# Attention pass, sync-engine schedule: edge-weight rows prefetched ahead of use, MLP feature loads and stores spread inside the trip, and the round boundaries that guard the DRAM weight buffer

A Trainium2 kernel in raw Bass, reviewed for correctness before it was run.

## The reference

~~~python
import numpy as np
import jax
import jax.numpy as jnp
def _softmax(x, axis=-1):
    return jax.nn.softmax(x, axis=axis)
def _gelu(x):
    return jax.nn.gelu(x, approximate=True)
def _silu(x):
    return jax.nn.silu(x)
def _sigmoid(x):
    return jax.nn.sigmoid(x)
def _layernorm(x, axis=-1, eps=1e-05):
    m = jnp.mean(x, axis=axis, keepdims=True)
    v = jnp.var(x, axis=axis, keepdims=True)
    return (x - m) / jnp.sqrt(v + eps)
def _scatter_add(tgt, idx, src, axis=0):
    return tgt.at[idx].add(src)
def _segment_sum(src, seg, n):
    return jax.ops.segment_sum(src, seg, n)
kernel_name = 'mk_gnn_resnorm_d4_gnn_r8_e02cb1'
def setup_inputs(seed: int=0):
    np.random.seed(seed)
    _w = jnp.asarray
    def _rec_inputs():
        import jax
        import jax.numpy as jnp
        _gk = jax.random.key(seed)
        x = -0.000202 + 1 * jax.random.normal(jax.random.fold_in(_gk, 1), (6250, 128), jnp.float32)
        _s = jax.random.randint(jax.random.fold_in(_gk, 2), (100000,), 0, 6250, jnp.int32)
        _d = jax.random.randint(jax.random.fold_in(_gk, 3), (100000,), 0, 6250, jnp.int32)
        _loop = jnp.arange(6250, dtype=jnp.int32)
        src = jnp.concatenate([_s, _d, _loop])
        dst = jnp.concatenate([_d, _s, _loop])
        _o = jnp.argsort(dst, stable=True)
        src = src[_o]
        dst = dst[_o]
        edge_attr_10 = jax.random.uniform(jax.random.fold_in(_gk, 12), (206250, 10), jnp.float32, 0.0, 1)
        edge_attr_32 = 0.000189758 + 1.00013 * jax.random.normal(jax.random.fold_in(_gk, 13), (206250, 32), jnp.float32)
        edge_attr_4 = 0.00121237 + 1.00026 * jax.random.normal(jax.random.fold_in(_gk, 14), (206250, 4), jnp.float32)
        edge_attr_64 = -8.16379e-05 + 0.999858 * jax.random.normal(jax.random.fold_in(_gk, 15), (206250, 64), jnp.float32)
        edge_weight = jax.random.uniform(jax.random.fold_in(_gk, 17), (206250,), jnp.float32, 0.0, 1)
        node_vec1 = jax.random.uniform(jax.random.fold_in(_gk, 18), (6250, 1), jnp.float32, 0.0, 1)
        return (x, src, dst, edge_attr_10, edge_attr_32, edge_attr_4, edge_attr_64, edge_weight, node_vec1)
    x, src, dst, edge_attr_10, edge_attr_32, edge_attr_4, edge_attr_64, edge_weight, node_vec1 = _rec_inputs()
    def _L0_gnn_setup():
        import jax, jax.numpy as jnp
        import numpy as np
        N = 6250
        E = 100000
        IN_F = 128
        OUT_F = 128
        NEG_SLOPE = 0.2
        EPS = 1e-10
        key = jax.random.key(seed)
        k1, k2, k3, k4 = jax.random.split(key, 4)
        h = jax.random.normal(k1, (N, IN_F), dtype=jnp.float32)
        edge_index = jax.random.randint(k2, (2, E), 0, N, dtype=jnp.int32)
        W = jax.random.normal(k3, (OUT_F, IN_F), dtype=jnp.float32) * (1.0 / np.sqrt(IN_F))
        lim = 1.414 * np.sqrt(6.0 / (2 * OUT_F + 1))
        a = jax.random.uniform(k4, (2 * OUT_F, 1), dtype=jnp.float32, minval=-lim, maxval=lim)
        return {'h': h, 'edge_index': edge_index, 'W': W, 'a': a}
    _L0_gnn_all = _L0_gnn_setup()
    _L0_gnn_in = {k: v for k, v in _L0_gnn_all.items() if k in ('W', 'a')}
    del _L0_gnn_all
    def _L1_gnn_setup():
        import jax, jax.numpy as jnp
        import numpy as np
        N_NODES = 6250
        N_EDGES = 100000
        D = 128
        LN_EPS = 1e-05
        key = jax.random.key(seed)
        ks = jax.random.split(key, 6)
        x = jax.random.normal(ks[0], (N_NODES, D), dtype=jnp.float32)
        edge_index = jax.random.randint(ks[1], (2, N_EDGES), 0, N_NODES, dtype=jnp.int32)
        agg_W = jax.random.normal(ks[2], (D, D), dtype=jnp.float32) / np.sqrt(D)
        agg_b = jnp.zeros((D,), dtype=jnp.float32)
        W = jax.random.normal(ks[3], (2 * D, D), dtype=jnp.float32) / np.sqrt(2 * D)
        b = jnp.zeros((D,), dtype=jnp.float32)
        gamma = jnp.ones((D,), dtype=jnp.float32)
        beta = jnp.zeros((D,), dtype=jnp.float32)
        return {'x': x, 'edge_index': edge_index, 'agg_W': agg_W, 'agg_b': agg_b, 'W': W, 'b': b, 'gamma': gamma, 'beta': beta}
    _L1_gnn_all = _L1_gnn_setup()
    _L1_gnn_in = {k: v for k, v in _L1_gnn_all.items() if k in ('agg_W', 'agg_b', 'W', 'b', 'gamma', 'beta')}
    del _L1_gnn_all
    def _L2_gnn_setup():
        import jax, jax.numpy as jnp
        import numpy as np
        N, E, MUL = (6250, 50000, 32)
        SQ3 = float(np.sqrt(3.0))
        key = jax.random.key(seed)
        ks = jax.random.split(key, 16)
        rn = lambda k, s: jax.random.normal(k, s, dtype=jnp.float32)
        return {'x': rn(ks[0], (N, 4 * MUL)), 'node_attr': jnp.ones((N, 1), jnp.float32), 'edge_src': jax.random.randint(ks[1], (E,), 0, N), 'edge_dst': jax.random.randint(ks[2], (E,), 0, N), 'edge_sh': rn(ks[3], (E, 4)), 'edge_scalars': jax.random.uniform(ks[4], (E, 10), dtype=jnp.float32), 'W_fc1': rn(ks[5], (10, 100)), 'W_fc2': rn(ks[6], (100, 4 * MUL)), 'W_sc0': rn(ks[7], (MUL, MUL)), 'W_sc1': rn(ks[8], (MUL, MUL)), 'W_l1_0': rn(ks[9], (MUL, MUL)), 'W_l1_1': rn(ks[10], (MUL, MUL)), 'W_l2_0': rn(ks[11], (2 * MUL, MUL)), 'W_l2_1': rn(ks[12], (2 * MUL, MUL)), 'W_alpha': rn(ks[13], (2 * MUL, 1))}
    _L2_gnn_all = _L2_gnn_setup()
    _L2_gnn_in = {k: v for k, v in _L2_gnn_all.items() if k in ('W_fc1', 'W_fc2', 'W_sc0', 'W_sc1', 'W_l1_0', 'W_l1_1', 'W_l2_0', 'W_l2_1', 'W_alpha')}
    del _L2_gnn_all
    def _L3_gnn_setup():
        import jax, jax.numpy as jnp
        import numpy as np
        N_NODES = 12500
        N_EDGES = 200000
        D = 128
        H = 8
        HD = D // H
        RAD_IN, SPH_IN, HID = (64, 32, 256)
        AVG_NUM_NEIGHBORS = 16.0
        def _mlp(x, w0, b0, w1, b1):
            return jax.nn.silu(x @ w0 + b0) @ w1 + b1
        key = jax.random.key(seed)
        ks = jax.random.split(key, 16)
        def glorot(k, shape):
            fan_in, fan_out = (shape[0], shape[1])
            s = jnp.sqrt(2.0 / (fan_in + fan_out))
            return jax.random.normal(k, shape, dtype=jnp.float32) * s
        return {'node_feats': jax.random.normal(ks[0], (N_NODES, D), dtype=jnp.float32), 'edge_feats': jax.random.normal(ks[1], (N_EDGES, RAD_IN), dtype=jnp.float32), 'chi_scalar': jax.random.normal(ks[2], (N_EDGES, SPH_IN), dtype=jnp.float32), 'cutoffs': jax.random.uniform(ks[3], (N_EDGES,), dtype=jnp.float32), 'senders': jax.random.randint(ks[4], (N_EDGES,), 0, N_NODES, dtype=jnp.int32), 'receivers': jax.random.randint(ks[5], (N_EDGES,), 0, N_NODES, dtype=jnp.int32), 'rad_w0': glorot(ks[6], (RAD_IN, HID)), 'rad_b0': jnp.zeros((HID,), jnp.float32), 'rad_w1': glorot(ks[7], (HID, D)), 'rad_b1': jnp.zeros((D,), jnp.float32), 'sph_w0': glorot(ks[8], (SPH_IN, HID)), 'sph_b0': jnp.zeros((HID,), jnp.float32), 'sph_w1': glorot(ks[9], (HID, D)), 'sph_b1': jnp.zeros((D,), jnp.float32), 'wq': glorot(ks[10], (D, D)), 'wk': glorot(ks[11], (D, D)), 'wv': glorot(ks[12], (D, D))}
    _L3_gnn_all = _L3_gnn_setup()
    _L3_gnn_in = {k: v for k, v in _L3_gnn_all.items() if k in ('rad_w0', 'rad_b0', 'rad_w1', 'rad_b1', 'sph_w0', 'sph_b0', 'sph_w1', 'sph_b1', 'wq', 'wk', 'wv')}
    del _L3_gnn_all
    return {'x': x, 'src': src, 'dst': dst, 'edge_attr_10': edge_attr_10, 'edge_attr_32': edge_attr_32, 'edge_attr_4': edge_attr_4, 'edge_attr_64': edge_attr_64, 'edge_weight': edge_weight, 'node_vec1': node_vec1, 'L0_gnn_W': _L0_gnn_in['W'], 'L0_gnn_a': _L0_gnn_in['a'], 'L1_gnn_agg_W': _L1_gnn_in['agg_W'], 'L1_gnn_agg_b': _L1_gnn_in['agg_b'], 'L1_gnn_W': _L1_gnn_in['W'], 'L1_gnn_b': _L1_gnn_in['b'], 'L1_gnn_gamma': _L1_gnn_in['gamma'], 'L1_gnn_beta': _L1_gnn_in['beta'], 'L2_gnn_W_fc1': _L2_gnn_in['W_fc1'], 'L2_gnn_W_fc2': _L2_gnn_in['W_fc2'], 'L2_gnn_W_sc0': _L2_gnn_in['W_sc0'], 'L2_gnn_W_sc1': _L2_gnn_in['W_sc1'], 'L2_gnn_W_l1_0': _L2_gnn_in['W_l1_0'], 'L2_gnn_W_l1_1': _L2_gnn_in['W_l1_1'], 'L2_gnn_W_l2_0': _L2_gnn_in['W_l2_0'], 'L2_gnn_W_l2_1': _L2_gnn_in['W_l2_1'], 'L2_gnn_W_alpha': _L2_gnn_in['W_alpha'], 'L3_gnn_rad_w0': _L3_gnn_in['rad_w0'], 'L3_gnn_rad_b0': _L3_gnn_in['rad_b0'], 'L3_gnn_rad_w1': _L3_gnn_in['rad_w1'], 'L3_gnn_rad_b1': _L3_gnn_in['rad_b1'], 'L3_gnn_sph_w0': _L3_gnn_in['sph_w0'], 'L3_gnn_sph_b0': _L3_gnn_in['sph_b0'], 'L3_gnn_sph_w1': _L3_gnn_in['sph_w1'], 'L3_gnn_sph_b1': _L3_gnn_in['sph_b1'], 'L3_gnn_wq': _L3_gnn_in['wq'], 'L3_gnn_wk': _L3_gnn_in['wk'], 'L3_gnn_wv': _L3_gnn_in['wv']}
def reference(x, src, dst, edge_attr_10, edge_attr_32, edge_attr_4, edge_attr_64, edge_weight, node_vec1, L0_gnn_W, L0_gnn_a, L1_gnn_agg_W, L1_gnn_agg_b, L1_gnn_W, L1_gnn_b, L1_gnn_gamma, L1_gnn_beta, L2_gnn_W_fc1, L2_gnn_W_fc2, L2_gnn_W_sc0, L2_gnn_W_sc1, L2_gnn_W_l1_0, L2_gnn_W_l1_1, L2_gnn_W_l2_0, L2_gnn_W_l2_1, L2_gnn_W_alpha, L3_gnn_rad_w0, L3_gnn_rad_b0, L3_gnn_rad_w1, L3_gnn_rad_b1, L3_gnn_sph_w0, L3_gnn_sph_b0, L3_gnn_sph_w1, L3_gnn_sph_b1, L3_gnn_wq, L3_gnn_wk, L3_gnn_wv):
    import jax
    import jax.numpy as jnp
    def _L0_gnn_ref(h, edge_index, W, a):
        import jax, jax.numpy as jnp
        import numpy as np
        N = 6250
        E = 100000
        IN_F = 128
        OUT_F = 128
        NEG_SLOPE = 0.2
        EPS = 1e-10
        Wh = h @ W.T
        rows = edge_index[0]
        cols = edge_index[1]
        a1 = a[:OUT_F, 0]
        a2 = a[OUT_F:, 0]
        s1 = Wh @ a1
        s2 = Wh @ a2
        e = jax.nn.leaky_relu(s1[rows] + s2[cols], negative_slope=NEG_SLOPE)
        e = e - jnp.max(e)
        exp_e = jnp.exp(e)
        sum_exp = jax.ops.segment_sum(exp_e, rows, num_segments=N)
        alpha = exp_e / (sum_exp[rows] + EPS)
        h_prime = jax.ops.segment_sum(alpha[:, None] * Wh[cols], rows, num_segments=N)
        return jax.nn.elu(h_prime)
    def _L1_gnn_ref(x, edge_index, agg_W, agg_b, W, b, gamma, beta):
        import jax, jax.numpy as jnp
        import numpy as np
        N_NODES = 6250
        N_EDGES = 100000
        D = 128
        LN_EPS = 1e-05
        row, col = (edge_index[0], edge_index[1])
        num_nodes = x.shape[0]
        nbr_sum = jax.ops.segment_sum(x[row], col, num_segments=num_nodes)
        deg = jax.ops.segment_sum(jnp.ones_like(col, dtype=x.dtype), col, num_segments=num_nodes)
        deg = jnp.clip(deg, 1.0)
        aggregated = nbr_sum / deg[:, None]
        agg_features = aggregated @ agg_W + agg_b
        combined = jnp.concatenate([x, agg_features], axis=-1)
        out = jax.nn.relu(combined @ W + b)
        mu = jnp.mean(out, axis=-1, keepdims=True)
        var = jnp.var(out, axis=-1, keepdims=True)
        out = (out - mu) * jax.lax.rsqrt(var + LN_EPS) * gamma + beta
        return out
    def _L2_gnn_ref(x, node_attr, edge_src, edge_dst, edge_sh, edge_scalars, W_fc1, W_fc2, W_sc0, W_sc1, W_l1_0, W_l1_1, W_l2_0, W_l2_1, W_alpha):
        import jax, jax.numpy as jnp
        import numpy as np
        N, E, MUL = (6250, 50000, 32)
        SQ3 = float(np.sqrt(3.0))
        n = x.shape[0]
        x0 = x[:, :MUL]
        x1 = x[:, MUL:].reshape(n, MUL, 3)
        a = node_attr
        inv = 1.0 / np.sqrt(MUL)
        inv2 = 1.0 / np.sqrt(2 * MUL)
        sc0 = x0 @ W_sc0 * inv * a
        sc1 = jnp.einsum('nuc,uv->nvc', x1, W_sc1) * inv * a[:, :, None]
        sc = jnp.concatenate([sc0, sc1.reshape(n, 3 * MUL)], axis=1)
        y0 = x0 @ W_l1_0 * inv * a
        y1 = jnp.einsum('nuc,uv->nvc', x1, W_l1_1) * inv * a[:, :, None]
        h = jax.nn.silu(edge_scalars @ W_fc1 / np.sqrt(10.0))
        w = h @ W_fc2 / np.sqrt(100.0)
        w00, w11 = (w[:, :MUL], w[:, MUL:2 * MUL])
        w01, w10 = (w[:, 2 * MUL:3 * MUL], w[:, 3 * MUL:])
        x0e = y0[edge_src]
        x1e = y1[edge_src]
        sh0 = edge_sh[:, :1]
        sh1 = edge_sh[:, 1:4]
        m00 = w00 * x0e * sh0
        m11 = w11 * jnp.einsum('euc,ec->eu', x1e, sh1) / SQ3
        m01 = w01[:, :, None] * x0e[:, :, None] * sh1[:, None, :]
        m10 = w10[:, :, None] * x1e * sh0[:, :, None]
        edge_feat = jnp.concatenate([m00, m11, m01.reshape(-1, 3 * MUL), m10.reshape(-1, 3 * MUL)], axis=1)
        sums = jax.ops.segment_sum(edge_feat, edge_dst, num_segments=n)
        cnt = jax.ops.segment_sum(jnp.ones((edge_feat.shape[0],), x.dtype), edge_dst, num_segments=n)
        mean = sums / jnp.maximum(cnt, 1.0)[:, None]
        mid0 = mean[:, :2 * MUL]
        mid1 = mean[:, 2 * MUL:].reshape(n, 2 * MUL, 3)
        alpha = mid0 @ W_alpha * inv2 * a
        c0 = mid0 @ W_l2_0 * inv2 * a
        c1 = jnp.einsum('nuc,uv->nvc', mid1, W_l2_1) * inv2 * a[:, :, None]
        conv = jnp.concatenate([c0, c1.reshape(n, 3 * MUL)], axis=1)
        return sc + alpha * conv
    def _L3_gnn_ref(node_feats, edge_feats, chi_scalar, cutoffs, senders, receivers, rad_w0, rad_b0, rad_w1, rad_b1, sph_w0, sph_b0, sph_w1, sph_b1, wq, wk, wv):
        import jax, jax.numpy as jnp
        import numpy as np
        N_NODES = 12500
        N_EDGES = 200000
        D = 128
        H = 8
        HD = D // H
        RAD_IN, SPH_IN, HID = (64, 32, 256)
        AVG_NUM_NEIGHBORS = 16.0
        def _mlp(x, w0, b0, w1, b1):
            return jax.nn.silu(x @ w0 + b0) @ w1 + b1
        n_nodes = node_feats.shape[0]
        w_ij = _mlp(edge_feats, rad_w0, rad_b0, rad_w1, rad_b1)
        w_ij = w_ij + _mlp(chi_scalar, sph_w0, sph_b0, sph_w1, sph_b1)
        w_ij = w_ij.reshape(-1, H, HD)
        q = (node_feats @ wq).reshape(-1, H, HD)[receivers]
        k = (node_feats @ wk).reshape(-1, H, HD)[senders]
        alpha = (q * w_ij * k).sum(axis=-1) / jnp.sqrt(jnp.float32(HD))
        alpha = alpha * cutoffs[:, None]
        v = (node_feats @ wv).reshape(-1, H, HD)[senders]
        out = jax.ops.segment_sum(alpha[..., None] * v, receivers, num_segments=n_nodes) / AVG_NUM_NEIGHBORS
        return out.reshape(n_nodes, D)
    edge_index = jnp.stack([src, dst])
    x = _layernorm(x + _L0_gnn_ref(x, edge_index, L0_gnn_W, L0_gnn_a), axis=-1)
    x = _layernorm(x + _L1_gnn_ref(x, edge_index, L1_gnn_agg_W, L1_gnn_agg_b, L1_gnn_W, L1_gnn_b, L1_gnn_gamma, L1_gnn_beta), axis=-1)
    x = _layernorm(x + _L2_gnn_ref(x, node_vec1, src, dst, edge_attr_4, edge_attr_10, L2_gnn_W_fc1, L2_gnn_W_fc2, L2_gnn_W_sc0, L2_gnn_W_sc1, L2_gnn_W_l1_0, L2_gnn_W_l1_1, L2_gnn_W_l2_0, L2_gnn_W_l2_1, L2_gnn_W_alpha), axis=-1)
    x = _layernorm(x + _L3_gnn_ref(x, edge_attr_64, edge_attr_32, edge_weight, src, dst, L3_gnn_rad_w0, L3_gnn_rad_b0, L3_gnn_rad_w1, L3_gnn_rad_b1, L3_gnn_sph_w0, L3_gnn_sph_b0, L3_gnn_sph_w1, L3_gnn_sph_b1, L3_gnn_wq, L3_gnn_wk, L3_gnn_wv), axis=-1)
    return x
_drawn_inputs = setup_inputs
def setup_inputs(seed=0):
    import zlib
    import numpy as np
    out = dict(_drawn_inputs(seed))
    spreads = {'L1_gnn_agg_b': (0.0, 0.1),
     'L1_gnn_b': (0.0, 0.1),
     'L1_gnn_gamma': (1.0, 0.2),
     'L1_gnn_beta': (0.0, 0.1),
     'L3_gnn_rad_b0': (0.0, 0.499),
     'L3_gnn_rad_b1': (0.0, 0.376),
     'L3_gnn_sph_b0': (0.0, 0.556),
     'L3_gnn_sph_b1': (0.0, 0.392)}
    factors = {'edge_attr_10': 8.0,
     'edge_attr_4': 8.0,
     'L2_gnn_W_fc1': 8.0,
     'L2_gnn_W_fc2': 8.0,
     'L2_gnn_W_l1_0': 8.0,
     'L2_gnn_W_l1_1': 8.0,
     'L2_gnn_W_l2_0': 8.0,
     'L2_gnn_W_l2_1': 8.0,
     'L2_gnn_W_alpha': 8.0}
    for name, (base, spread) in spreads.items():
        noise = np.random.default_rng([zlib.crc32(name.encode()), seed]).standard_normal(out[name].shape)
        drawn = base * np.exp(spread * noise) if base else spread * noise
        out[name] = jnp.asarray(drawn.astype(out[name].dtype))
    for name, factor in factors.items():
        out[name] = (out[name] * factor).astype(out[name].dtype)
    return out
~~~

## The kernel before

This version passed the check below.

Parts that the change does not touch are left out, as marked.

~~~python
from contextlib import ExitStack
import concourse.bass as bass
import numpy as np
from concourse import mybir
f32 = mybir.dt.float32
bf16 = mybir.dt.bfloat16
i32 = mybir.dt.int32
f16 = mybir.dt.float16
ALU = mybir.AluOpType
ACT = mybir.ActivationFunctionType
AX = mybir.AxisListType
P = 128
N = 6250
E = 206250
D = 128
NW = -(-N // P)
NP = NW * P
PAD = NP - 1
T = 4
GE = T * P
S = 4
NI = -(-E // (S * GE))
NG = NI * S
NT = NG * T
EP = NT * P
EA = EP + S * GE
R = 7
NB = NW // R
MUL = 32
HEADS, HD = 8, 16
HID = 256
SG = 8
NSG = NT // SG
KW = 16
NK = NP // KW
CW = NP // 8
T0 = 5
VB = 8
UB = 3
COUNT_PAIR0, COUNT_PAIR1 = {0: 0, 3: 1, 5: 2}, {1: 0, 4: 1, 6: 2}
COUNT_HALF0, COUNT_HALF1 = {2: 0, 5: 1, 7: 2}, {3: 0, 5: 1, 7: 2}
FP = NT // 16
U_CONV = UB * (NK // VB)
N_CONV = 61
U_ATT = U_CONV + N_CONV
LN_EPS = 1e-5
SOFT_EPS = 1e-10
# ... lines 48 to 66 left out
class RowNorm:
    def __init__(self, nc, st, name):
        self.parts = st.enter_context(nc.sbuf_tensor(f"{name}_parts", [P, 2, R, 6], f32))
        self.mean_var = st.enter_context(nc.sbuf_tensor(f"{name}_mean_var", [P, 2, R, 2], f32))
        self.var_ready = nc.alloc_semaphore(f"{name}_var_ready")
        self.root_ready = nc.alloc_semaphore(f"{name}_root_ready")
# ... lines 73 to 106 left out
class EdgeCounts:
    def __init__(self, nc, st):
        def sb(name, shape, dt=f32):
            return st.enter_context(nc.sbuf_tensor(f"count_{name}", shape, dt))
# ... lines 111 to 120 left out
        self.ps = st.enter_context(nc.psum_tensor("count_ps", [P, 2, 2, 512], f32))
# ... lines 122 to 183 left out
def count_take(nc, act, c, i, v):
    k, b = VB * i + v, v % 2
    ps = c.ps[:, b, :, 0:CW // 2]
    act.wait_ge(c.counted, 2 + k + 1)
    act.wait_ge(c.stored[v % 4], 16 * (2 * i + v // 4 + 1))
    nc.scalar.activation(c.counts[:, v % 4].rearrange("p (h c) -> p h c", h=2), ps, ACT.Copy).then_inc(c.copied, 1)
    act.wait_ge(c.measured, k + 1)
    nc.scalar.activation(c.gaps[:, b].rearrange("p (h c) -> p h c", h=2), ps, ACT.Relu, scale=-1e30, bias=c.big[:]).then_inc(c.gap_done, 1)
def count_edges(nc, at, mlp, c_dram):
    with ExitStack() as st:
        c = EdgeCounts(nc, st)
        mlp.psum(nc, st, "count")
        with nc.Block() as block:
            @block.sync
            def _(sp):
                def body(i, first):
                    u = UB * i
                    for v in range(VB):
# ... lines 202 to 206 left out
                        if v in (1, 4, 6):
                            mlp.load_next(sp, u + v // 2 - (v > 1))
                        sp.wait_ge(c.copied, k + 1)
                        sp.dma_start(c_dram[bass.ds(k * P, P), :], c.counts[:, v % 4]).then_inc(c.stored[v % 4], 16)
                for s in range(4):
                    sp.sem_inc(c.stored[s], 16)
                body(0, True)
                with sp.Fori(1, NK // VB) as i:
                    body(i, False)
                mlp.store(sp, UB * (NK // VB) - 1)
                for s in range(4):
                    sp.wait_ge(c.stored[s], 16 * (2 * (NK // VB) + 1))
                mlp.stored(sp, UB * (NK // VB) - 1)
            @block.tensor
            def _(pe):
# ... lines 222 to 247 left out
            def _(dve):
# ... lines 249 to 253 left out
                def body(i, first):
                    for v in range(VB):
# ... lines 256 to 260 left out
                        if v > 1:
                            count_measure(nc, dve, c, at, i, v - 2)
                        elif not first:
                            count_measure(nc, dve, c, at, i - 1, VB - 2 + v)
                        if v == 0 and not first:
                            mlp.vector(nc, dve, UB * i - 1)
                        if v in (4, 6):
# ... lines 268 to 274 left out
def best_edge(nc, c, ident, best, s2_rows, top):
    wide = NK // 4
    with ExitStack() as st:
        ps = st.enter_context(nc.psum_tensor("best_ps", [P, 4, P], f32))
        by_node = st.enter_context(nc.sbuf_tensor("best_by_node", [wide, 4, KW], f32))
        best_turned = nc.alloc_semaphore("best_turned")
        best_mine = nc.alloc_semaphore("best_mine")
        best_all = nc.alloc_semaphore("best_all")
# ... lines 283 to 304 left out
def soft_sums(nc, c_dram, s_nodes, s1_dram, wh, top, acc):
    widths = (17, 16, 16)
    firsts = (0, 17, 33)
    widest = max(widths) * P
    rounds = (NW - 1) // 6
    with ExitStack() as st:
        def sb(name, shape, dt=f32):
            return st.enter_context(nc.sbuf_tensor(f"soft_{name}", shape, dt))
# ... lines 313 to 317 left out
        ps = st.enter_context(nc.psum_tensor("soft_ps", [P, 6, 512], f32))
# ... lines 319 to 330 left out
        with nc.Block() as block:
            @block.sync
            def _(sp):
# ... lines 334 to 337 left out
                for p in range(3):
# ... lines 339 to 341 left out
                    sp.dma_start(s1_row[:, 0:wide], s1_dram[firsts[p] * P:firsts[p] * P + wide].partition_broadcast(P)).then_inc(s1_in[p], 16)
                    with sp.Fori(0, rounds) as i:
                        for r in range(6):
                            load(p, 6 * i + r, NW * p + 6 * i + r, (p + r) % 3)
                    load(p, NW - 1, NW * p + NW - 1, p % 3)
            @block.vector
            def _(dve):
# ... lines 349 to 374 left out
                for p in range(3):
                    n0 = NW * p
                    clear(p)
                    with dve.Fori(0, rounds) as i:
                        for r in range(6):
                            n = n0 + 6 * i + r
# ... lines 381 to 385 left out
            def _(act):
# ... lines 387 to 394 left out
                for p in range(3):
                    n0 = NW * p
                    act.wait_ge(s1_in[p], 16)
                    with act.Fori(0, rounds) as i:
                        for r in range(6):
                            both(p, 6 * i + r, n0 + 6 * i + r, (n0 + r) % 2)
                    both(p, NW - 1, n0 + NW - 1, (n0 + NW - 1) % 2)
            @block.tensor
            def _(pe):
# ... lines 404 to 409 left out
                for p in range(3):
                    n0 = NW * p
                    pe.wait_ge(cleared, p + 1)
                    with pe.Fori(0, rounds) as i:
                        for r in range(6):
                            sums(p, 6 * i + r, n0 + 6 * i + r, (n0 + r) % 2)
# ... lines 416 to 424 left out
class SpanWork:
    def __init__(self, nc, st, keys, whole, mask):
        def sb(name, shape, dt=f32):
            return st.enter_context(nc.sbuf_tensor(f"span_{name}", shape, dt))
# ... lines 429 to 434 left out
        self.ends_ready = nc.alloc_semaphore("span_ends_ready")
        self.ends_reduced = nc.alloc_semaphore("span_ends_reduced")
# ... lines 437 to 487 left out
class LaneSums:
    def __init__(self, nc, st, name, iota, spans, acc, width, banks=3):
        self.iota, self.spans, self.acc = iota, spans, acc
        sem = nc.alloc_semaphore
        self.hot = st.enter_context(nc.sbuf_tensor(f"{name}_hot", [P, S, T, P], f32))
        self.hot_x = st.enter_context(nc.sbuf_tensor(f"{name}_hot_x", [P, SG, P], f32))
        self.in_turn = st.enter_context(nc.sbuf_tensor(f"{name}_in_turn", [P, SG], f32))
        part = st.enter_context(nc.psum_tensor(f"{name}_part", [P, banks, 512], f32))
# ... lines 496 to 514 left out
def lane_window(nc, first, j):
    return nc.s_assert_within(first + j, 0, NW, skip_runtime_bounds_check_because="spans hold windows of real nodes, and one more window is kept")
def lane_add_part(nc, c, part, first, j, k):
    upper, lower = c.spans.upper[:, bass.ds(k, 1)], c.spans.lower[:, bass.ds(k, 1)]
# ... lines 519 to 521 left out
def lane_sums(nc, pe, c, s, g, k, rows):
# ... lines 523 to 526 left out
    for t in range(T):
        ins = nc.tensor.matmul(part, c.hot[:, s, t, :], rows[:, t, :], start=half == 0 and t == 0, stop=half == 1 and t == T - 1)
    ins.then_inc(c.sums_done, 1)
def lane_sums_x(nc, pe, c, s, k, rows):
# ... lines 531 to 568 left out
class EdgeMlp:
    NC = HID // P
    def __init__(self, nc, st, a, w_dram, label):
        def sb(name, shape, dt=f32):
            return st.enter_context(nc.sbuf_tensor(f"{label}_{name}", shape, dt))
        def sem(name):
            return nc.alloc_semaphore(f"{label}_{name}")
# ... lines 576 to 614 left out
    def psum(self, nc, st, name):
        bank = st.enter_context(nc.psum_tensor(f"{name}_mlp", [P, 3, GE], f32))
        self.hid_ps, self.w_ps = bank[:, 0:2], bank[:, 2]
    def load(self, sp, u):
        sp.dma_start(self.feats[0:3 * P // 4], self.a["feats"][:, bass.ds(u * GE, GE)]).then_inc(self.feats_in, 16)
    def load_next(self, sp, u):
        sp.wait_ge(self.hid_sum, 1 + 2 * self.NC * (u + 1))
        self.load(sp, u + 1)
    def store(self, sp, u):
        sp.wait_ge(self.w_taken, 1 + u + 1)
        sp.dma_start(self.w_dram[:, bass.ds(u * T * D, T * D)], self.w[:].rearrange("p t f -> p (t f)")).then_inc(self.w_stored, 16)
    def stored(self, sp, u):
        sp.wait_ge(self.w_stored, 16 * (u + 2))
    def finished(self, sp, u):
        self.stored(sp, u)
        sp.wait_ge(self.feats_in, 16 * (u + 2))
    def tensor_first(self, nc, pe, u, chunks):
# ... lines 632 to 654 left out
    def vector(self, nc, dve, u):
        dve.wait_ge(self.w_sum, 1 + u + 1)
        dve.wait_ge(self.w_stored, 16 * (u + 1))
        nc.vector.tensor_tensor(self.w[:], self.w_ps.rearrange("p (t f) -> p t f", t=T),
                                self.b1[:, 0].unsqueeze(1).to_broadcast([P, T, D]), ALU.add).then_inc(self.w_taken, 1)
    def tensor_step(self, nc, pe, u, s, per):
        if per == 2:
            if s % 2 == 0:
                self.tensor_first(nc, pe, u + s // 2, range(2 * self.NC))
# ... lines 664 to 667 left out
        else:
            self.tensor_second(nc, pe, u, range(T // 2 * (s - 2), T // 2 * (s - 1)))
    def scalar_step(self, nc, act, u, s, per):
        if per == 2:
            if s % 2 == 0:
                self.scalar(nc, act, u + s // 2, range(2 * self.NC))
        elif s < 2:
            self.scalar(nc, act, u, range(self.NC * s, self.NC * (s + 1)))
    def vector_step(self, nc, dve, u, s, per, first):
        if s == 0 and not first:
            self.vector(nc, dve, u - 1)
        elif s == 2 and per == 2:
            self.vector(nc, dve, u)
    def sync_body(self, sp, u, per, first):
        if not first:
            self.store(sp, u - 1)
        self.load_next(sp, u)
        if per == 2:
            self.store(sp, u)
            self.load_next(sp, u + 1)
def mean_sums(nc, shared, c_dram, x_ext, fours, acc, degree, x, beta, shifted):
    CH = 7
    wide = CH * P
    groups = (range(0, 4), range(4, CH))
    with ExitStack() as st:
        def sb(name, shape, dt=f32):
            return st.enter_context(nc.sbuf_tensor(f"mean_{name}", shape, dt))
# ... lines 695 to 699 left out
        turn_ps = st.enter_context(nc.psum_tensor("mean_turn_ps", [P, 2, 4 * P], f32))
        sum_ps = st.enter_context(nc.psum_tensor("mean_sum_ps", [P, 512], f32))
# ... lines 702 to 710 left out
        with nc.Block() as block:
# ... lines 712 to 716 left out
            def _(sp):
                def load(w, m):
                    sp.dma_start(counts[:, m], c_dram[bass.ds(w * P, P), m * wide:(m + 1) * wide]).then_inc(counts_in[m], 16)
                def body(w, last):
                    for m in range(CH):
                        if not last:
                            sp.wait_ge(rest_done, CH * w + m + 1)
                            load(w + 1, m)
# ... lines 725 to 730 left out
            def _(act):
# ... lines 732 to 741 left out
                def body(w, last):
                    for m in range(CH):
                        copy(w, m, 0)
                        if m + 2 < CH:
                            split(w, m + 2)
                        elif not last:
                            split(w + 1, m + 2 - CH)
                        copy(w, m, 1)
# ... lines 750 to 756 left out
            def _(dve):
# ... lines 758 to 770 left out
                def body(w, last):
                    for m in range(CH):
                        if m + 2 < CH:
                            split(w, m + 2)
                        elif not last:
                            split(w + 1, m + 2 - CH)
                    take(w)
# ... lines 778 to 784 left out
            def _(pe):
# ... lines 786 to 795 left out
                def sums(w, m, h):
                    n = 2 * CH * w + 2 * m + h
                    pe.wait_ge(copy_done, 2 + n + 1)
                    if m == 0 and h == 0:
                        pe.wait_ge(sum_taken, w + 1)
                    for b in groups[h]:
# ... lines 802 to 805 left out
                def body(w, last):
                    for m in range(CH):
                        turn(w, m, 1)
                        sums(w, m, 0)
                        if m + 1 < CH:
                            turn(w, m + 1, 0)
                        elif not last:
                            turn(w + 1, 0, 0)
                        sums(w, m, 1)
# ... lines 815 to 820 left out
class MeanLayer:
    def __init__(self, nc, st):
        def sb(name, shape, dt=f32):
            return st.enter_context(nc.sbuf_tensor(f"first_{name}", shape, dt))
# ... lines 825 to 836 left out
class ConvLayer:
    def __init__(self, nc, st, a):
        def sb(name, shape, dt=f32):
            return st.enter_context(nc.sbuf_tensor(f"second_{name}", shape, dt))
        self.w_z = sb("w_z", [P, 2, D + 1])
        self.w_qkv = sb("w_qkv", [P, 3 * D])
        self.loaded = nc.alloc_semaphore("second_loaded")
        self.loads = [(self.w_z[:], a["L2_out"].rearrange("(k p) f -> p k f", p=P)), (self.w_qkv[:], a["L3_wqkv"])]
def soft_end(nc, shared, a, acc, tmp, x, wh, stat, first, node_scale):
# ... lines 846 to 855 left out
    with nc.psum_tensor("soft_end_ps", [P, 2, 512], f32) as w_ps, nc.Block() as block:
# ... lines 857 to 925 left out
def mean_nodes(nc, shared, first, ident, x, wh, acc, tmp, stat, degree, node_scale, y_rows):
    with ExitStack() as st:
        norm_agg = RowNorm(nc, st, "mean_nodes_norm_agg")
        norm = RowNorm(nc, st, "mean_nodes_norm")
        turned = st.enter_context(nc.sbuf_tensor("mean_nodes_turned", [P, 4, 2 * P], f32))
        turned_y = st.enter_context(nc.sbuf_tensor("mean_nodes_turned_y", [P, 2, 4 * P], f32))
        both = st.enter_context(nc.sbuf_tensor("mean_nodes_both", [P, 2, R, 2 * D], f32))
        bank = st.enter_context(nc.psum_tensor("mean_nodes_bank", [P, 4, 512], f32))
        bank_y = st.enter_context(nc.psum_tensor("mean_nodes_bank_y", [P, 2, 4 * P], f32))
        y_ps = st.enter_context(nc.psum_tensor("mean_nodes_y_ps", [P, 2, 512], f32))
# ... lines 936 to 1061 left out
def conv_nodes(nc, shared, second, ident, x, acc, sums, q_parts, node_scale, kv_rows):
    with ExitStack() as st:
        turned = st.enter_context(nc.sbuf_tensor("conv_nodes_turned", [P, 4, 2 * P], f32))
        turned_q = st.enter_context(nc.sbuf_tensor("conv_nodes_turned_q", [P, 2, 4 * P], f32))
        conv = st.enter_context(nc.sbuf_tensor("conv_nodes_conv", [P, 4, R, D + 1], f32))
        gate = st.enter_context(nc.sbuf_tensor("conv_nodes_gate", [P, 2, R], f32))
        qkv = st.enter_context(nc.sbuf_tensor("conv_nodes_qkv", [P, 3, R, 3 * D], f32))
        bank = st.enter_context(nc.psum_tensor("conv_nodes_bank", [P, 4, 512], f32))
        bank_q = st.enter_context(nc.psum_tensor("conv_nodes_bank_q", [P, 2, 4 * P], f32))
        q_ps = st.enter_context(nc.psum_tensor("conv_nodes_q_ps", [P, 2, 512], f32))
# ... lines 1072 to 1211 left out
def last_nodes(nc, shared, x, sums, out):
    with ExitStack() as st:
        norm = RowNorm(nc, st, "last_norm")
        rows_done = nc.alloc_semaphore("last_rows_done")
        stored = nc.alloc_semaphore("last_stored")
        added = nc.alloc_semaphore("last_added")
        with nc.Block() as block:
            @block.sync
            def _(sp):
                for b in range(NB):
                    sp.wait_ge(rows_done, b + 1)
                    full = R if b < NB - 1 else R - 1
                    first = R * b * P
                    sp.dma_start(out[first:first + full * P, :].rearrange("(w p) f -> p w f", p=P), x[:, R * b:R * b + full, :]).then_inc(stored, 16)
                whole = (NW - 1) * P
                sp.dma_start(out[whole:N, :], x[0:N - whole, NW - 1, :]).then_inc(stored, 16)
                sp.wait_ge(stored, 16 * (NB + 1))
            @block.gpsimd
            def _(pool):
# ... lines 1231 to 1250 left out
def begin(nc, st, shared, a, mlp, at, x, wh, s_nodes, s2_rows, spans, lane_iota, own_lane, ident, fours, node_scale,
          lo_dram, ends_dram, words_dram, s_dram):
    def sb(name, shape, dt=f32):
        return st.enter_context(nc.sbuf_tensor(name, shape, dt))
# ... lines 1255 to 1277 left out
    ps = st.enter_context(nc.psum_tensor("wh_ps", [P, banks + 1, 4 * P], f32))
    s_ps = st.enter_context(nc.psum_tensor("s_ps", [P, 2, P], f32))
# ... lines 1280 to 1302 left out
    with nc.Block() as block:
        @block.sync
        def _(sp):
# ... lines 1306 to 1337 left out
            sp.dma_start(x[:], a["x"]).then_inc(shared.x_in, 16)
            if node_scale is not None:
                sp.dma_start(node_scale[:, 0], a["node_vec"]).then_inc(shared.x_in, 16)
            sp.wait_ge(s_in, 16 * (KW + 1))
# ... lines 1342 to 1435 left out
def gnn_kernel(nc, a, out):
    top = ExitStack()
    def dram(name, shape, dt=f32):
        return nc.dram_tensor(name, shape, dt).ap()
    def sb(st, name, shape, dt=f32):
        return st.enter_context(nc.sbuf_tensor(name, shape, dt))
# ... lines 1442 to 1502 left out
def conv_edges(nc, shared, a, iota, spans, y_dram, acc, after, mlp):
    with ExitStack() as st:
        sem = nc.alloc_semaphore
        def sb(name, shape, dt=f32):
            return st.enter_context(nc.sbuf_tensor(f"conv_{name}", shape, dt))
# ... lines 1508 to 1520 left out
        hid_ps = st.enter_context(nc.psum_tensor("conv_hid_ps", [P, GE], f32))
        w_ps = st.enter_context(nc.psum_tensor("conv_w_ps", [P, 2, T, D], f32))
# ... lines 1523 to 1530 left out
        w_done = sem("conv_w_done")
        msg_done = sem("conv_msg_done")
        staged = [sem(f"conv_staged{s}") for s in range(S)]
        gathered = [sem(f"conv_gathered{s}") for s in range(S)]
# ... lines 1535 to 1557 left out
        with nc.Block() as block:
            @block.sync
            def _(sp):
                def load_scalars(p, g):
                    for n in range(2):
                        sp.dma_start(scalars[rows_of(n), p, :], a["scalars"][:, bass.ds((g + n) * GE, GE)]).then_inc(scalars_in[p], 16)
                def load_indices(s, g):
                    sp.dma_start(stage[:, s], a["src_tiles"][:, bass.ds(g * T, T)]).then_inc(staged[s], 16)
                for s in range(S):
                    load_indices(s, s)
                for p in range(2):
                    load_scalars(p, 2 * p)
                def body(i, unit, first):
                    for s in range(S):
                        sp.wait_ge(gathered[s], 16 * T * (i + 1))
                        load_indices(s, S * (i + 1) + s)
                        if s % 2 == 1:
                            sp.wait_ge(hid_sum, S * i + s + 1)
                            load_scalars(s // 2, S * (i + 1) + s - 1)
                    if unit:
                        mlp.sync_body(sp, U_CONV + i, 1, first)
                body(0, True, True)
                with sp.Fori(1, N_CONV) as i:
                    body(i, True, False)
                mlp.store(sp, U_ATT - 1)
                with sp.Fori(N_CONV, NI) as i:
                    body(i, False, False)
                mlp.finished(sp, U_ATT - 1)
                for p in range(2):
                    sp.wait_ge(scalars_in[p], 32 * (NI + 1))
                for s in range(S):
                    sp.wait_ge(staged[s], 16 * (NI + 1))
            @block.scalar
            def _(act):
# ... lines 1592 to 1594 left out
                def body(i, unit, last=False):
                    for s in range(S):
                        act.wait_ge(w_done, S * i + s + 1)
                        silu(S * (i + 1) + s, s)
                        if s < 2 or not last:
                            lane_hot(nc, act, c, (s + 2) % S, S * i + s + 2)
                        if unit:
# ... lines 1602 to 1606 left out
                with act.Fori(0, N_CONV) as i:
                    body(i, True)
                with act.Fori(N_CONV, NI - 1) as i:
                    body(i, False)
                body(NI - 1, False, True)
            @block.gpsimd
            def _(pool):
                with pool.Fori(0, NI) as i:
                    for s in range(S):
                        pool.wait_ge(staged[s], 16 * (i + 1))
# ... lines 1617 to 1623 left out
            def _(pe):
# ... lines 1625 to 1642 left out
                def body(i, early, unit):
                    for s in range(S):
                        g = S * i + s
                        pe.wait_ge(hid_done, g + 4)
                        first(s, i + 2)
                        pe.wait_ge(msg_done, 1 + g + 1)
                        second(g + 2, (s + 2) % S)
                        lane_sums(nc, pe, c, s, g, 2 * i + s // 2, msgs[:, s])
                        if s == 2:
                            turns(i, 1)
                        elif s == 0 and not early:
                            turns(i - 1, S - 1)
                        if unit:
                            mlp.tensor_step(nc, pe, U_CONV + i, s, 1)
                body(0, True, True)
                with pe.Fori(1, N_CONV) as i:
                    body(i, False, True)
                with pe.Fori(N_CONV, NI) as i:
                    body(i, False, False)
                turns(NI - 1, S - 1)
            @block.vector
            def _(dve):
                def message(i, s):
# ... lines 1666 to 1672 left out
                    sh1 = hs[:, :, 1:4].unsqueeze(3).to_broadcast([P, T, 3, MUL])
                    dve.wait_ge(msg_done, 1 + g)
                    dve.wait_ge(gathered[s], 16 * T * (i + 1))
                    own.mark(nc.vector.tensor_tensor(t11[:], y1, sh1, ALU.mult))
# ... lines 1677 to 1688 left out
                    own.wait_for(4)
                    nc.vector.tensor_tensor(msg[:, :, MUL:2 * MUL], w[:, :, 3], dot[:], ALU.mult).then_inc(msg_done, 1)
                def add(i, s):
                    k = 2 * i + s // 2
                    lane_add(nc, dve, c, s, S * i + s, k, Reach(dve, spans, k))
                def body(i, first, unit):
                    for s in range(S):
                        message(i, s)
                        if s == 1 and not first:
                            add(i - 1, S - 1)
                        if s == 3:
                            add(i, 1)
                        if unit and s == 1 and not first:
                            mlp.vector(nc, dve, U_CONV + i - 1)
                dve.sem_inc(rows_used, S)
                dve.sem_inc(msg_done, 1)
                dve.wait_ge(harm_in, 64)
                vector_lane_start(dve, c)
# ... lines 1707 to 1709 left out
                mlp.vector(nc, dve, U_ATT - 1)
                with dve.Fori(N_CONV, NI) as i:
                    body(i, False, False)
                add(NI - 1, S - 1)
def attention_edges(nc, a, iota, own_lane, spans, lo_dram, w_dram, q_parts, spare, kv_dram, acc, mlp):
    with ExitStack() as st:
        sem = nc.alloc_semaphore
        def sb(name, shape, dt=f32):
            return st.enter_context(nc.sbuf_tensor(f"att_{name}", shape, dt))
        c = LaneSums(nc, st, "att", iota, spans, acc, D, banks=2)
        mlp.psum(nc, st, "att")
        twos = 98
        assert U_ATT + 2 * twos == NG
        def unit_of(i):
            return U_ATT + 2 * i
        kv_rows = sb("kv_rows", [P, S, T, 2 * D])
        w_rows = sb("w_rows", [P, S, T, D])
        stage = sb("stage", [P, S, T], i32)
        lanes = sb("lanes", [P, S, GE], bf16)
        hot_t = sb("hot_t", [P, S, GE], bf16)
        q_rows = spare.rearrange("p (s t h) f -> p s t h f", s=S, t=T)
        def in_halves(ap):
            return ap.rearrange("p t (h f) -> p t h f", h=2)
        q_both = sb("q_both", [P, 2, 3, D], bf16)
        q_both_x = sb("q_both_x", [P, 3, D], bf16)
        in_turn = sb("in_turn_q", [P, 2, T])
        cut = sb("cut", [P, NT])
        cut_in = sem("att_cut_in")
        cut_scaled = sem("att_cut_scaled")
        qk = sb("qk", [P, T, D])
        alpha = sb("alpha", [P, T, HEADS])
        msgs = sb("msgs", [P, S, T, D])
        q_ps = st.enter_context(nc.psum_tensor("att_q_ps", [P, 3, T, D], f32))
        own_done = sem("att_own_done")
        turn = sem("att_turn")
        msg_done = sem("att_msg_done")
        hot_t_done = sem("att_hot_t_done")
        q_near = sem("att_q_near")
        q_ready = sem("att_q_ready")
        q_done = sem("att_q_done")
        q_copied = sem("att_q_copied")
        q_near_x = sem("att_q_near_x")
        q_ready_x = sem("att_q_ready_x")
        q_done_x = sem("att_q_done_x")
        q_taken_x = sem("att_q_taken_x")
        masked = sem("att_masked")
        staged = [sem(f"att_staged{s}") for s in range(S)]
        gathered = [sem(f"att_gathered{s}") for s in range(S)]
        w_in = [sem(f"att_w_in{s}") for s in range(S)]
        lanes_in = [sem(f"att_lanes_in{s}") for s in range(S)]
        with nc.Block() as block:
            @block.sync
            def _(sp):
                def load_lanes(s, g):
                    sp.dma_start(lanes[:, s], lo_dram[bass.ds(g * GE, GE)].partition_broadcast(P)).then_inc(lanes_in[s], 16)
                def load_indices(s, g):
                    sp.dma_start(stage[:, s], a["src_tiles"][:, bass.ds(g * T, T)]).then_inc(staged[s], 16)
                def load_w(s, g):
                    sp.wait_ge(msg_done, g + 1)
                    sp.dma_start(w_rows[:, s].rearrange("p t f -> p (t f)"),
                                 w_dram[:, bass.ds(g * T * D, T * D)]).then_inc(w_in[s], 16)
                sp.dma_start(cut[:], a["cut"]).then_inc(cut_in, 16)
                for s in range(S):
                    load_indices(s, s)
                for s in range(S):
                    load_lanes(s, s)
                def body(i, per, first):
                    for s in range(S):
                        load_w(s, S * i + s)
                        sp.wait_ge(gathered[s], 16 * T * (i + 1))
                        load_indices(s, S * (i + 1) + s)
                        sp.wait_ge(hot_t_done, S * i + s + 1)
                        load_lanes(s, S * (i + 1) + s)
                    if per:
                        mlp.sync_body(sp, unit_of(i), per, first)
                body(0, 2, True)
                rounds = [1, 52, 75, 88, 95, twos]
                for r0, r1 in zip(rounds, rounds[1:]):
                    if r0 > 1:
                        mlp.stored(sp, S * r1 - 1)
                    with sp.Fori(r0, r1) as i:
                        body(i, 2, False)
                mlp.store(sp, NG - 1)
                mlp.finished(sp, NG - 1)
                with sp.Fori(twos, NI - 1) as i:
                    body(i, 0, False)
                for s in range(S):
                    load_w(s, S * (NI - 1) + s)
            @block.scalar
            def _(act):
                def copy_q(g, s):
                    act.wait_ge(q_done, 1 + g + 1)
                    act.wait_ge(msg_done, g + 1)
                    nc.scalar.activation(q_rows[:, s], in_halves(q_ps[:, s % 2]), ACT.Copy).then_inc(q_copied, 1)
                def body(i, per, last=False):
                    for s in range(S):
                        lane_hot(nc, act, c, s, S * i + s)
                        if s < 2 or not last:
                            copy_q(S * i + s + 2, (s + 2) % S)
                        if per:
                            mlp.scalar_step(nc, act, unit_of(i), s, per)
                mlp.silu_first(nc, act)
                copy_q(0, 0)
                copy_q(1, 1)
                with act.Fori(0, twos) as i:
                    body(i, 2)
                with act.Fori(twos, NI - 1) as i:
                    body(i, 0)
                body(NI - 1, 0, True)
            @block.gpsimd
            def _(pool):
                with pool.Fori(0, NI) as i:
                    for s in range(S):
                        pool.wait_ge(staged[s], 16 * (i + 1))
                        pool.wait_ge(msg_done, S * i + s + 1)
                        pool.sem_inc(turn, 1)
                        for t in range(T):
                            pool.indirect_dma_start(
                                kv_rows[:, s, t, :], None, kv_dram,
                                bass.IndirectOffsetOnAxis(ap=stage[:, s, t:t + 1], axis=0)).then_inc(gathered[s], 16)
            @block.tensor
            def _(pe):
                def pick_q(s, slot, both):
                    for t in range(T):
                        for n in range(3):
                            ins = nc.tensor.matmul(q_ps[:, slot, t, :], hot_t[:, s, t * P:(t + 1) * P], both[:, n, :],
                                                   start=n == 0, stop=n == 2)
                    return ins
                def sums(i, s):
                    g, k = S * i + s, 2 * i + s // 2
                    pe.wait_ge(msg_done, S + g + 1)
                    lane_sums(nc, pe, c, s, g, k, msgs[:, s])
                def turns(i, s):
# ... lines 1843 to 1852 left out
                def pick(g, s, k):
                    pe.wait_ge(hot_t_done, g + 1)
                    pe.wait_ge(q_ready, k + 1)
                    pick_q(s, s % 2, q_both[:, s // 2]).then_inc(q_done, 1)
                def body(i, first, per, last=False):
                    for s in range(S):
                        g, k = S * i + s, 2 * i + s // 2
                        if s < 2 or not last:
                            pe.wait_ge(q_copied, g + 1)
                            pick(g + 2, (s + 2) % S, k + 1)
                        pick_q_x(k, s)
                        if per == 2 and s % 2 == 0:
                            mlp.tensor_first(nc, pe, unit_of(i) + s // 2, range(2))
                        if s > 0:
                            sums(i, s - 1)
                        elif not first:
                            sums(i - 1, S - 1)
                        if s == 3:
                            turns(i, 1)
                        elif s == 1 and not first:
                            turns(i - 1, S - 1)
                        if per == 2 and s % 2 == 0:
                            mlp.tensor_first(nc, pe, unit_of(i) + s // 2, range(2, 4))
                        elif per:
                            mlp.tensor_step(nc, pe, unit_of(i), s, per)
                pe.sem_inc(q_done, 1)
                pe.sem_inc(q_done_x, 1)
# ... lines 1880 to 1882 left out
                body(0, True, 2)
                with pe.Fori(1, twos) as i:
                    body(i, False, 2)
                with pe.Fori(twos, NI - 1) as i:
                    body(i, False, 0)
                body(NI - 1, False, 0, True)
                sums(NI - 1, S - 1)
                turns(NI - 1, S - 1)
            @block.vector
            def _(dve):
                def columns(s, count, g):
                    dve.wait_ge(lanes_in[s], count)
                    dve.wait_ge(q_done, g - 2)
                    nc.vector.tensor_scalar(hot_t[:, s], lanes[:, s], own_lane[:], None, ALU.is_equal).then_inc(hot_t_done, 1)
                def both_windows(to, reach, k, j, near_sem, near_count):
                    upper, lower = spans.upper[:, bass.ds(k, 1)], spans.lower[:, bass.ds(k, 1)]
# ... lines 1899 to 1927 left out
                def add(i, s):
                    k = 2 * i + s // 2
                    lane_add(nc, dve, c, s, S * i + s, k, Reach(dve, spans, k))
                def body(i, first, last, per):
                    own = Steps(dve, own_done, i * (4 * S))
                    for s in range(S):
                        g, k = S * i + s, 2 * i + s // 2
                        if s % 2 == 1 and not last:
                            q_windows(s // 2, k + 2, g)
                        if s < 1 or not last:
                            columns((s + 3) % S, 16 * (i + 1 + (s >= 1)), g + 3)
                        dve.wait_ge(gathered[s], 16 * T * (i + 1))
# ... lines 1940 to 1948 left out
                        nc.vector.tensor_tensor(msgs[:, s].rearrange("p t (h d) -> p t h d", h=HEADS), v,
                                                over(alpha[:], [P, T, HEADS, HD], 3), ALU.mult).then_inc(msg_done, 1)
                        if s == 1 and not first:
                            add(i - 1, S - 1)
                        if s == 3:
                            add(i, 1)
                        if per:
                            mlp.vector_step(nc, dve, unit_of(i), s, per, first)
                dve.sem_inc(msg_done, S)
                dve.sem_inc(q_taken_x, 1)
                vector_lane_start(dve, c)
# ... lines 1960 to 1964 left out
                for s in range(S - 1):
                    dve.wait_ge(lanes_in[s], 16)
                    nc.vector.tensor_scalar(hot_t[:, s], lanes[:, s], own_lane[:], None, ALU.is_equal).then_inc(hot_t_done, 1)
                body(0, True, False, 2)
                with dve.Fori(1, twos) as i:
                    body(i, False, False, 2)
                mlp.vector(nc, dve, NG - 1)
                with dve.Fori(twos, NI - 1) as i:
                    body(i, False, False, 0)
                body(NI - 1, False, True, 0)
                add(NI - 1, S - 1)
def laid_out(inputs):
    z = {k: np.asarray(v) for k, v in inputs.items()}
# ... lines 1978 to 2029 left out
def kernel(**inputs):
# ... lines 2031 to 2034 left out
    aps = {k[3:]: nc.dram_tensor(k, v.shape, mybir.dt.from_np(v.dtype), kind="ExternalInput").ap() for k, v in arrays.items()}
    out = nc.dram_tensor("out_x", (N, D), f32, kind="ExternalOutput").ap()
# ... lines 2037 to 2040 left out
~~~

## The change

The sync engine should fetch each group's weight rows as soon as their SBUF slot falls free, so that the vector engine finds them ready. The first four groups are loaded before the loop. Each later step then reloads the slot of the message that has just finished. The MLP's feature loads and result stores move from the end of the trip to steps 1 and 3, next to the work that feeds and consumes them. The loop's split points and `mlp.stored` waits are shifted because the loads now read further ahead in `w_dram`.

~~~diff
--- before.py
+++ after.py
@@ -1764,38 +1764,49 @@
                     sp.dma_start(lanes[:, s], lo_dram[bass.ds(g * GE, GE)].partition_broadcast(P)).then_inc(lanes_in[s], 16)
                 def load_indices(s, g):
                     sp.dma_start(stage[:, s], a["src_tiles"][:, bass.ds(g * T, T)]).then_inc(staged[s], 16)
                 def load_w(s, g):
-                    sp.wait_ge(msg_done, g + 1)
                     sp.dma_start(w_rows[:, s].rearrange("p t f -> p (t f)"),
                                  w_dram[:, bass.ds(g * T * D, T * D)]).then_inc(w_in[s], 16)
                 sp.dma_start(cut[:], a["cut"]).then_inc(cut_in, 16)
                 for s in range(S):
                     load_indices(s, s)
                 for s in range(S):
                     load_lanes(s, s)
+                for s in range(S):
+                    load_w(s, s)
                 def body(i, per, first):
                     for s in range(S):
-                        load_w(s, S * i + s)
+                        g = S * i + s
                         sp.wait_ge(gathered[s], 16 * T * (i + 1))
-                        load_indices(s, S * (i + 1) + s)
-                        sp.wait_ge(hot_t_done, S * i + s + 1)
-                        load_lanes(s, S * (i + 1) + s)
-                    if per:
-                        mlp.sync_body(sp, unit_of(i), per, first)
+                        load_indices(s, g + S)
+                        sp.wait_ge(hot_t_done, g + 1)
+                        load_lanes(s, g + S)
+                        if s > 0 or not first:
+                            sp.wait_ge(msg_done, S + g)
+                            load_w((s - 1) % S, g - 1 + S)
+                        if per and s == 1:
+                            if per == 2:
+                                mlp.load_next(sp, unit_of(i))
+                            if not first:
+                                mlp.store(sp, unit_of(i) - 1)
+                        if per and s == 3:
+                            mlp.load_next(sp, unit_of(i) + per - 1)
+                            if per == 2:
+                                mlp.store(sp, unit_of(i))
                 body(0, 2, True)
-                rounds = [1, 52, 75, 88, 95, twos]
+                rounds = [1, 51, 75, 88, 95, twos]
                 for r0, r1 in zip(rounds, rounds[1:]):
                     if r0 > 1:
-                        mlp.stored(sp, S * r1 - 1)
+                        mlp.stored(sp, S * r1 + S - 1)
                     with sp.Fori(r0, r1) as i:
                         body(i, 2, False)
                 mlp.store(sp, NG - 1)
                 mlp.finished(sp, NG - 1)
                 with sp.Fori(twos, NI - 1) as i:
                     body(i, 0, False)
-                for s in range(S):
-                    load_w(s, S * (NI - 1) + s)
+                sp.wait_ge(msg_done, S * NI)
+                load_w(S - 1, NG - 1)
             @block.scalar
             def _(act):
                 def copy_q(g, s):
                     act.wait_ge(q_done, 1 + g + 1)
~~~

## The check

The check is the build for the chip, then a run in the instruction-level simulator with its race detector on. The run must end, and the outputs must be finite and agree with the reference within bounds. The ways it can end:

A. it passes
B. a data race: two accesses to the same memory (SBUF, PSUM or DRAM) that nothing orders, a PSUM bank conflict among them
C. a semaphore race: a wait that different increments can meet, or an increment or clear that is not ordered with a wait and can change what the wait sees
D. deadlock or hang: instructions wait on each other for ever, whether the build finds the cycle, the simulator stops, or the run times out
E. NaN or inf turns up in an output or on the way
F. wrong values: finite, but they differ from the reference by more than the check allows
G. a read of memory that was never written or still holds another tile's data, or an access out of bounds
H. the build refuses the kernel: no space, an operand or instruction that the hardware rules do not allow, or a check of the builder such as low-precision accumulation
I. the chip stops the program with an error

## The review, before the run

**Constants.** NW = 49, NP = 6272, NK = 392, so U_CONV = 3·49 = 147 and U_ATT = 208. NI = 101 and NG = 404. `unit_of(i)` = 208 + 2i, and the assert 208 + 196 = 404 holds.

**w_rows slots: safe.** At group index g = 4i+s, `load_w((s - 1) % S, g - 1 + S)` fills the slot of group g-1 after `wait_ge(msg_done, S + g)`. `msg_done` starts at S, so g messages are done and group g-1 has been consumed. This is the old distance, since group g' still waits for g'+1.

**w_rows coverage: safe.** Groups 0..3 are preloaded, and trip 0 skips s = 0. Trip 99 ends with group 402. The tail waits for 404 and loads 403 into slot 3. Each group is loaded once, and one load per `w_in[s]` is in flight.

**Preload without a wait: safe.** Like the `stage` and `lanes` loads, it opens the block. Groups 0..3 of `w_dram` were stored in an earlier pass that ended with a `stored` wait.

**Feature buffer: safe.** `load_next(u)` at s = 1 waits for the hidden sums of unit u, which TensorE makes at s = 0. Unit u+1 is then ready for s = 2. `load_next(u+1)` at s = 3 follows the s = 2 sums.

**Stores within a trip: safe.** `store(unit_of(i) - 1)` at s = 1 follows the vector step at s = 0, and `store(unit_of(i))` at s = 3 follows the one at s = 2. `vector` waits for the previous store, so only one store is in flight on `w_stored`.

**Indices and lanes: safe.** VectorE needs the lanes of group g+3 at step g. The sync engine issues them at step g-1, before its wait for message g-2. No cycle arises.

**w_dram read after write.** The last load in a round ending at r1 is group 4(r1-1)+6 = 4·r1+2. The first round ends at 51, so it reads up to 206, and units up to 207 were stored before this pass. Later rounds wait with `mlp.stored(sp, S * r1 + S - 1)`, that is unit 4·r1+3, one more than is read. This orders the reads, so no DRAM race is visible.

**Can each `stored` wait be met?** This is the place that deserves the least trust. The same sync engine issues the stores, so a wait ahead of round r0 can count only on stores issued up to trip r0-1. The last of those is `unit_of(r0 - 1)` = 206 + 2·r0.

- r0 = 51, r1 = 75: waits for unit 303; issued up to 308. Met.
- r0 = 75, r1 = 88: waits for 355; issued up to 356. Met.
- r0 = 88, r1 = 95: waits for 383; issued up to 382. **Not met.**
- r0 = 95, r1 = 98: waits for 395; issued up to 396. Met.

Before trip 88 the sync engine waits for `w_stored` ≥ 16·(383+2) = 6160. The semaphore begins with a credit of 16: `vector` for unit 0 needs 16, and `stored(u)` after u+1 stores expects 16·(u+2). Stores of units 0..382 bring it to 6144.

Unit 383 is `unit_of(88) - 1`, and its `store` stands at s = 1 of trip 88, behind this wait. No other engine increments `w_stored`. The sync engine blocks for ever, and the other engines then starve for weights, lanes and indices.

The old code waited there for unit 4·95-1 = 379 against 382 issued, so it passed. The new reads need only 382, which is exactly what has been issued. `S * r1 + S - 2` would therefore have sufficed, and the surplus unit closes the cycle.

**Anything earlier?** Slots, semaphores and DRAM regions are ordered in trips 0..87. Shapes, dtypes and arithmetic are unchanged, and the dynamic slices stay inside `w_dram`.

Chances: A 3%, B 2%, C 1%, D 92%, E 0.5%, F 0.5%, G 0.5%, H 0.5%, I 0%.
Forecast: D.

## The result

The version deadlocked.

~~~text
DeadlockException: Deadlock detected!
simulate(): machine quiescent with 5 timeline(s) still parked — deadlock:
  core 0 I-11120: parked on SemWait { wait: SyncWait { sync_type: semaphore, id: 108, ant_name: Some("mlp_w_stored"), wait_mode: sem_ge_imm, wait_value: Some(6160), wait_reg: None }, receive_overhead_ns: 0 }
  core 0 I-11675: parked on SemWait { wait: SyncWait { sync_type: semaphore, id: 205, ant_name: Some("att_q_done"), wait_mode: sem_ge_reg, wait_value: None, wait_reg: Some("Activation_tmp_11672") }, receive_overhead_ns: 4 }
  core 0 I-12671: parked on SemWait { wait: SyncWait { sync_type: semaphore, id: 202, ant_name: Some("att_hot_t_done"), wait_mode: sem_ge_reg, wait_value: None, wait_reg: Some("PE_tmp_12586") }, receive_overhead_ns: 12 }
  core 0 I-14495: parked on SemWait { wait: SyncWait { sync_type: semaphore, id: 224, ant_name: Some("att_lanes_in0"), wait_mode: sem_ge_reg, wait_value: None, wait_reg: Some("DVE_tmp_14491") }, receive_overhead_ns: 11 }
  core 0 I-17582: parked on SemWait { wait: SyncWait { sync_type: semaphore, id: 212, ant_name: Some("att_staged0"), wait_mode: sem_ge_reg, wait_value: None, wait_reg: Some("Pool_tmp_11938") }, receive_overhead_ns: 8 }
  Core 0: SP waits for an instruction of its own.
  The program has branches, so an instruction said to be still to come may never run.
  Core 0: SP is stuck at I-11120 (RegisterMove, just after kernel.py:625): mlp_w_stored (Sem108) is 6144 and must be >= 6160. SP I-11201 (DMACopy, kernel.py:625) would add 16, but comes 21 instructions after this wait, on the same engine; 4 more instructions would add to it.
  Core 0: DVE is stuck at I-14495 (RegisterAlu, just before kernel.py:1907): att_lanes_in0 (Sem224) is 1424 and must be >= 1440. SP I-11145 (DMACopy, kernel.py:1764) would add 16, but comes 7 instructions after I-11120, where SP is stuck; 2 more instructions would add to it.
  Core 0: PL is stuck at I-17582 (FusedRegOps, just before kernel.py:1838): att_staged0 (Sem212) is 1424 and must be >= 1440. SP I-11137 (DMACopy, kernel.py:1766) would add 16, but comes 4 instructions after I-11120, where SP is stuck; 2 more instructions would add to it.
  Core 0: ACT is stuck at I-11675 (EventSemaphore, just before kernel.py:1814): att_q_done (Sem205) is 357 and must be >= 358. PE I-12435 (Matmult, kernel.py:1846) adds 1 on each pass of its loop, and PE is stuck in that loop at I-12671; 9 more instructions would add to it.
  ... the rest is left out
~~~

## The repair

A later version passed the same check. Against the failing version:

~~~diff
--- before.py
+++ after.py
@@ -1788,19 +1788,19 @@
                             if per == 2:
                                 mlp.load_next(sp, unit_of(i))
                             if not first:
                                 mlp.store(sp, unit_of(i) - 1)
                         if per and s == 3:
                             mlp.load_next(sp, unit_of(i) + per - 1)
                             if per == 2:
                                 mlp.store(sp, unit_of(i))
                 body(0, 2, True)
-                rounds = [1, 51, 75, 88, 95, twos]
+                rounds = [1, 51, 74, 87, 93, 96, twos]
                 for r0, r1 in zip(rounds, rounds[1:]):
                     if r0 > 1:
                         mlp.stored(sp, S * r1 + S - 1)
                     with sp.Fori(r0, r1) as i:
                         body(i, 2, False)
                 mlp.store(sp, NG - 1)
                 mlp.finished(sp, NG - 1)
                 with sp.Fori(twos, NI - 1) as i:
                     body(i, 0, False)
~~~

## Why

**The fault.** The round split

`rounds = [1, 51, 75, 88, 95, twos]`

and the guard ahead of each round

`mlp.stored(sp, S * r1 + S - 1)`

together ask for a store that the sync engine has not yet issued.

**What a wait can count on.** The sync engine both waits on `w_stored` and issues the stores that raise it. Ahead of round r0, its last issued store is `store(unit_of(i))` of trip r0-1, which is unit 208 + 2(r0-1) = 206 + 2·r0. The guard asks for unit 4·r1 + 3.

- r0 = 51: needs 303, has 308.
- r0 = 75: needs 355, has 356.
- r0 = 88: needs 383, has 382.
- r0 = 95: needs 395, has 396.

**How the change broke it.** The old guard, `mlp.stored(sp, S * r1 - 1)`, asked for four units fewer. With the old rounds its slack was 11, 5, 3 and 5 units. Adding four overdraws only the place whose slack was 3.

**The order of events.** In the sync engine's code the guard ahead of round 88 comes first. Inside that round, at s = 1, comes `mlp.store(sp, unit_of(i) - 1)`, whose unit in trip 88 is 383. The guard is the waiter and that later store is the holder, on the same engine. `stored(u)` waits for 16·(u+2), so unit 383 gives 16·385 = 6160. The credit of 16 and the stores of units 0..382 give 16·384 = 6144. The tool prints "mlp_w_stored (Sem108) is 6144 and must be >= 6160", and places the missing DMACopy "21 instructions after this wait, on the same engine".

**The other engines follow.** `att_lanes_in0` stands at 1424 = 16·89, which is the preload and the loads of trips 0..87. VectorE at s = 1 waits for 16·(i+2) = 1440, so i = 88. Pool waits for `att_staged0` ≥ 16·(i+1) = 1440, so i = 89. ScalarE waits for `att_q_done` 358 = 1+g+1, group 356. TensorE waits on `att_hot_t_done`; its value is not printed, but the column of group 356 is what VectorE lacks lanes for.

**The repair.** The only changed line is

`rounds = [1, 51, 74, 87, 93, 96, twos]`.

The guards now need 299, 351, 375, 387 and 395, against 308, 354, 380, 392 and 398 issued. Each is met by a store issued earlier. Merely replacing 95 by 94 would move the trouble. The guard at 94 would need 395 with 394 issued, hence the extra round.

This cures the fault. The guard formula is untouched and still covers every read of the round that it stands before: the last load of a round is group 4·(r1-1)+3-1+4 = 4·r1+2.

**What has nothing to do with it.** The `w_rows` preload, `wait_ge(msg_done, S + g)`, the tail load and the moved `load_next` and `store` calls all remain in the version that passed. The first split at 51 also remains. The round that it ends has no guard, and the split keeps that round's reads at 206 or below, within the units stored before the pass.

**Not settled.** The guard asks for one unit more than the round reads. `S * r1 + S - 2` with the failing rounds would need 382 of 382 at round 88 and fits at the others, but this is not run.

## On a chip

Yes, it would hang: by the code as printed, only the sync engine's own later stores can raise `w_stored` to the value it waits for, whatever the timing. The page "Debugging Trainium Hangs" of the Trainium skill lists unsatisfiable semaphore waits among the usual causes of kernel hangs; no chip run is shown.

## The review in hindsight

The review was right on both cause and letter. The deciding step was to treat the guard as something that must be satisfiable as well as sufficient: "The same sync engine issues the stores, so a wait ahead of round r0 can count only on stores issued up to trip r0-1." It then worked out all four guarded boundaries and did not stop after the two that fit. It found 383 needed against 382 issued, and predicted 6144 and 6160, which are the tool's numbers.

Its check of `w_dram` reads alone would have passed the change, because there the larger wait looks like extra safety. Its suggestion of `S * r1 + S - 2` is consistent with the arithmetic but remains not run; the repair shown moved the boundaries.

## What to carry to other kernels

When an engine waits for work that it issues itself, check the wait both ways: that it covers what follows, and that everything it asks for was issued earlier in that engine's own code. When a prefetch distance grows and the guard grows with it, recompute the slack at every hand-chosen loop split, since only the tightest one may fail. One surplus unit in a guard can turn a safety margin into a wait that nothing can meet.
